# A change to a kernel

A Trainium2 kernel in raw Bass. Each change is traced through the code before it is run; then its result is given, and at the end why.

## The inputs

From the reference program:

~~~python
kernel_name = 'mk_decoder_preln_d1_seqx_r8_6795c0'
~~~

The reference program's inputs, by name, type and shape:

~~~text
x: float32 [128, 64, 128]
ctx_1024: float32 [128, 64, 128]
mask_BxS2_if1: int32 [128, 64]
L0_attn_Wq: float32 [128, 128]
L0_attn_Wk: float32 [128, 128]
L0_attn_Wv: float32 [128, 128]
L0_attn_Wo: float32 [128, 128]
L0_ffn_ln_scale: float32 [128]
L0_ffn_ln_bias: float32 [128]
L0_ffn_gate_w: float32 [8, 128]
L0_ffn_Wg: float32 [8, 128, 256]
L0_ffn_Wu: float32 [8, 128, 256]
L0_ffn_Wd: float32 [8, 256, 128]
L0_ffn_sWg: float32 [128, 256]
L0_ffn_sWu: float32 [128, 256]
L0_ffn_sWd: float32 [256, 128]
~~~

## The kernel

This version passes the check below. Parts that the changes do not touch are left out, as marked.

~~~python
import numpy as np
import concourse.bass as bass
from concourse import mybir
from contextlib import ExitStack
F32 = mybir.dt.float32
BF16 = mybir.dt.bfloat16
F32R = mybir.dt.float32r
I32 = mybir.dt.int32
ALU = mybir.AluOpType
ACT = mybir.ActivationFunctionType
AX = mybir.AxisListType.X
P = 128
SEQS, T, D = 128, 64, 128
TOKENS = SEQS * T
H, DH = 16, 8
HALF = DH // 2
TILES = TOKENS // P
GT = 4
GROUPS = TILES // GT
GS = GT * P // T
GN = GT * P
R, C = 8, 2
# ... lines 23 to 28 left out
SHARED_FROM = GROUPS + 2
BEHIND = 4
RING = 4
E, INTER, TOP = 8, 256, 2
# ... lines 33 to 40 left out
PARTS = (EARLY, GROUPS - EARLY)
PART_TILES = [(TOP * GN * n + E * (P - 1)) // P for n in PARTS]
# ... lines 43 to 45 left out
PART_SPARE = [m - TOP * GT * n for m, n in zip(PART_TILES, PARTS)]
PART_ROWS = [E * r + m * P for r, m in zip(REGIONS, PART_SPARE)]
PART_AT = (0, PART_ROWS[0])
EARLY_SUM, SUM_EVERY = PART_FIRST[1] + UNROLL - 1, 3
ROWS = sum(PART_ROWS)
ROW = D + 2
NOWHERE = 1 << 20
LAG = 6
E_RING = 6
TILE_BITS = 7
C_STEPS = 21
X_FIRST = 4 * GT
# ... lines 58 to 63 stand in the diff
CONST_AT = dict(zip(CONST, np.cumsum([0, *CONST.values()])[:-1].tolist()))
CONST_N = sum(CONST.values())
def shape_constants():
    c = np.zeros((P, CONST_N), np.float32)
# ... lines 68 to 70 left out
    part("ident")[:] = np.eye(P)
    part("late")[:] = np.where((p % T)[:, None] < np.arange(T)[None, :], NEVER, 0.0)
    inv = np.float32(10000.0) ** (-np.arange(HALF, dtype=np.float32) / np.float32(HALF))
    ang = (p % T).astype(np.float32)[:, None] * inv[None, :].astype(np.float32)
    part("cos")[:] = np.cos(ang)
    part("turn")[:] = np.concatenate([-np.sin(ang), np.sin(ang)], axis=1)
    part("row")[:] = (p // DH % RH)[:, None] == np.arange(RH)[None, :]
    part("half")[:] = (p // T)[:, None] == np.arange(C)[None, :]
# ... lines 79 to 81 left out
    n = np.arange(GT * TOP)
    part("place")[:] = p[:, None] + (n // TOP * P + n % TOP * TOKENS)[None, :]
# ... lines 84 to 87 left out
def on(g):
    return not isinstance(g, int) or 0 <= g < GROUPS
def since(g, first):
    return not isinstance(g, int) or g >= first
def decoder_block(nc, x, ctx, mask, wq, wk, wv, wo, ln_scale, ln_bias, gate_w, wg, wu, wd, swg, swu, swd,
                  consts, out):
    routed = nc.dram_tensor("routed", [ROWS, ROW], F32, kind="Internal").ap()
    mixed = nc.dram_tensor("mixed", [TOP * TOKENS, D], F32, kind="Internal").ap()
    with ExitStack() as stack:
        def sb(name, shape, dt=F32):
            room_of[name] = -(-nc.sbuf_base // SB_ALIGN) * SB_ALIGN
            return stack.enter_context(nc.sbuf_tensor(name, shape, dt))
# ... lines 100 to 104 left out
        banks = [pair[:, n * 512:(n + 1) * 512] for pair in (pair_x, pair_y) for n in range(2)]\
            + [stack.enter_context(nc.psum_tensor(f"bank{n}", [P, 512], F32)) for n in range(4, 8)]
        A_O, B_O, FRONT0, FRONT1 = 4, 5, 6, 7
        S_UP, S_O = ((0, 1), (2, 3)), (4, 5)
        F_UP, F_HT, F_X, F_O = (0, 1, 2), (3, 4), 6, (5, 7)
        X = sb("X", [P, TILES, D])
# ... lines 111 to 120 left out
        before = sb("before", [P, P], BF16)
# ... lines 122 to 129 left out
        ident, late, cos, turn, row, halves, order = (
            const(n) for n in ("ident", "late", "cos", "turn", "row", "half", "order"))
# ... lines 132 to 135 left out
        a_xn = sb("a_xn", [P, GT, D])
        a_xnT = sb("a_xnT", [P, GN])
        qk = sb("qk", [P, GT * 2 * D])
        rot = sb("rot", [P, GT * 2 * D])
        phi = sb("phi", [P, GT * 2 * D])
# ... lines 141 to 148 left out
        a_y = sb("a_y", [P, GT, D])
# ... lines 150 to 154 left out
        b_xn = sb("b_xn", [P, GT, D])
        ctxP = sb("ctxP", [P, GT, D])
        ctxD = sb("ctxD", [P, GS, D])
        maskB = sb("maskB", [P, GN], I32)
# ... lines 159 to 164 left out
        ExT = sb("ExT", [P, 2, 2, R // 2, C, T])
        b_rec = sb("b_rec", [P, 2, R * C])
        c_stat = sb("c_stat", [P, GT, 6])
        c_mv = sb("c_mv", [P, GT, 2])
# ... lines 169 to 175 stand in the diff
        c_min = sb("c_min", [P, TOP, GT])
        c_pick = sb("c_pick", [P, TOP, GT, E])
        c_sel = sb("c_sel", [P, GT, E], BF16)
        c_m = sb("c_m", [P, GT])
        c_best = sb("c_best", [P, TOP, GT])
        c_pos = sb("c_pos", [P, GT, E])
        c_hit = sb("c_hit", [P, TOP, GT, E])
        c_at = sb("c_at", [P, GT, TOP])
        c_idx = sb("c_idx", [P, 2, GT, TOP], I32)
        c_place = sb("c_place", [P, GT, TOP])
        c_base = sb("c_base", [P, len(PARTS) * E])
        pad = sb("pad", [P, ROW])
        tick = sb("tick", [P, 2])
        t_cnt = sb("t_cnt", [1, len(PARTS) * E])
        t_int = sb("t_int", [1, len(PARTS) * E], I32)
        t_nt = sb("t_nt", [1, len(PARTS) * E])
# ... lines 192 to 196 left out
        t_pad = sb("t_pad", [1, len(PARTS) * E], I32)
        t_expert = sb("t_expert", [1, TILE_MAX], I32)
        t_row = sb("t_row", [1, TILE_MAX], I32)
# ... lines 200 to 207 left out
        f_x = in_room_of("ExT", "f_x", [P, UNROLL, ROW], F32)
# ... lines 209 to 216 left out
        f_y = in_room_of("Ex", "f_y", [P, UNROLL, D], F32)
        y_in = Cblk[:].rearrange("p m b i c r q e -> p (m b i c r q e)")
        y_in2 = Kblk[:].rearrange("p m s r n -> p (m s r n)")
        names = """w_in x_in0 x_in1 x_in2 con_in s_in ffw_in set_z set_ps set_cp set_ps2 set_d
            a_st a_ag a_pw a_rsd a_xnd a_xnT_ps a_xnTd a_qk_ps a_qkd a_v_ps a_vd a_r2 a_r1 a_mn a_ex a_ph
            a_qT_ps a_kT_ps a_qb a_s a_am a_av a_dn a_rc a_yd a_yT_ps a_yTd a_o a_x1
# ... lines 223 to 235 stand in the diff
        block = stack.enter_context(nc.Block())
        tok = x.rearrange("(t s) k d -> (s k) t d", s=2)
        tok_out = out.rearrange("(t s) k d -> (s k) t d", s=2)
        ctx_v = ctx.rearrange("b k d -> k b d")
        ctx_p = ctx.rearrange("(t s) k d -> (s k) t d", s=2)
        mixed_v = mixed.rearrange("(o t p) d -> o p t d", o=TOP, p=P)
        def group(i):
            return bass.ds(i * GT, GT)
        def steps(step):
            for s in range(-3, GROUPS + BEHIND + 1):
# ... lines 246 to 250 left out
        def s_is_last(s):
            return isinstance(s, int) and s == GROUPS + BEHIND - 1
# ... lines 253 to 265 left out
        def _(sp):
# ... lines 267 to 274 left out
            def load_ctx(j):
                sp.dma_start(ctxP[:, :, :], ctx_p[:, group(j), :]).then_inc(S["b_in"], 16)
                for half in range(2):
                    sp.dma_start(ctxD[half * T:(half + 1) * T, :, :],
                                 ctx_v[:, bass.ds(j * GS, GS), :]).then_inc(S["b_in"], 16)
                sp.dma_start(maskB[:, :], mask[bass.ds(j * GS, GS), :].rearrange("b k -> (b k)")
                             .rearrange("(o n) -> o n", o=1).to_broadcast([P, GN])).then_inc(S["b_in"], 16)
# ... lines 282 to 288 left out
            for at, r, spare in zip(PART_AT, REGIONS, PART_SPARE):
                sp.dma_start(routed[at + E * r:at + E * r + spare * P, :].rearrange("(n p) f -> p n f", p=P),
                             pad[:, :].rearrange("p (o f) -> p o f", o=1).to_broadcast([P, spare, ROW]))\
                    .then_inc(S["t_spare"], 16)
            with sp.Fori(1, GROUPS) as j:
# ... lines 294 to 299 left out
            sp.wait_ge(S["a_s"], NP * GROUPS)
            sp.wait_ge(S["b_s"], NP * GROUPS)
# ... lines 302 to 306 left out
            def pad_lists(part):
                for e in range(E):
# ... lines 309 to 311 left out
                    sp.dma_start(routed[bass.ds(at, P), :], pad[:, :]).then_inc(S["t_padded"], 16)
            def load_tile(n):
                t, u = divmod(n, UNROLL)
                at = sp.value_load(t_row[0:1, n:n + 1], min_val=0, max_val=ROWS - P)
                if t:
                    sp.wait_ge(f_out[u], 16 * t)
                sp.dma_start(f_x[:, u, :], routed[bass.ds(at, P), :]).then_inc(f_in[u], 16)
# ... lines 319 to 328 left out
                sp.dma_start(tok_out[:, group(i), :], X[:, group(i), :]).then_inc(S["y_st"], 16)
            sp.wait_ge(S["t_ch"], 1)
            pad_lists(0)
# ... lines 332 to 339 stand in the diff
            for n in range(UNROLL, TILE_MAX):
                if n == PART_FIRST[1]:
                    sp.wait_ge(S["t_padded"], 16 * E * len(PARTS))
# ... lines 343 to 355 left out
            for i in range(EARLY, GROUPS):
                load_mixed(i)
            sp.wait_ge(S["y_st"], 16 * GROUPS)
        @block.tensor
        def _(pe):
            pe.wait_ge(S["con_in"], 16)
            pe.wait_ge(S["w_in"], 7 * 16)
            for n in range(4):
                pe.transpose(banks[0][:, n * D:(n + 1) * D], a_xn[:, n, :], ident)
            pe.transpose(banks[1][:, 0:E], b_xn[0:E, 0, :], ident[0:E, 0:E]).then_inc(S["set_ps"], 1)
# ... lines 366 to 369 left out
            def a_norm_T(f, d):
# ... lines 371 to 373 left out
                elif since(f, 1):
                    pe.wait_ge(S["a_ph"], 2 * f)
                for t in range(GT):
                    ins = pe.transpose(banks[FRONT0][:, t * P:(t + 1) * P], a_xn[:, t, :], ident)
                ins.then_inc(S["a_xnT_ps"], 1)
            def a_project(f, h):
                if on(h):
                    pe.wait_ge(S["b_cTd"], h + 1)
                elif f >= 1:
                    pe.wait_ge(S["a_ph"], 2 * f)
                pe.wait_ge(S["a_xnTd"], f + 1)
                for m, bank in enumerate((FRONT1, FRONT0)):
                    for t in range(2):
                        n = 2 * m + t
                        ins = pe.matmul(banks[bank][:, t * 2 * D:(t + 1) * 2 * D], a_xnT[:, n * P:(n + 1) * P],
                                        wqkvT[:, 0:2 * D], start=True, stop=True)
                    ins.then_inc(S["a_qk_ps"], 1)
            def a_project_v(f):
                pe.wait_ge(S["a_qkd"], 2 * f + 1)
# ... lines 393 to 407 left out
            def a_q_T(f, h, c):
                pe.wait_ge(S["a_r1"], f + 1)
                pe.wait_ge(S["a_r2"], 2 * f + 2)
# ... lines 411 to 416 left out
                turned_T(FRONT1, 0).then_inc(S["a_qT_ps"], 1)
            def a_k_T(f, h, d):
                if on(d):
                    pe.wait_ge(S["c_read"], d + 1)
                elif on(h):
                    pe.wait_ge(S["a_yTd"], h + 1)
                turned_T(FRONT0, 1).then_inc(S["a_kT_ps"], 1)
            def a_mask_first(a, j):
# ... lines 425 to 431 left out
                for i in range(2):
                    half = slice(i * T, (i + 1) * T)
# ... lines 434 to 436 left out
            def b_mask_first(b, j, par):
# ... lines 438 to 443 left out
                for i in range(2):
                    half = slice(i * T, (i + 1) * T)
# ... lines 446 to 488 left out
            def a_out_T(h, f, d):
                pe.wait_ge(S["a_yd"], 2 * h + 2)
                if on(f):
                    pe.wait_ge(S["a_qkd"], 2 * f + 2)
# ... lines 493 to 507 left out
            def b_ctx_T(h, a):
# ... lines 509 to 513 left out
                for b in range(GS // 2):
                    ins = pe.transpose(banks[FRONT1][:, b * P:(b + 1) * P], ctxP[:, b, :], ident)
                ins.then_inc(S["b_cT_ps"], 1)
            def b_norm_T(h, f):
# ... lines 518 to 520 left out
                for t in range(GT):
                    ins = pe.transpose(banks[FRONT1][:, t * P:(t + 1) * P], b_xn[:, t, :], ident)
                ins.then_inc(S["b_qT_ps"], 1)
            def b_probs_T(b, j, a, a_j):
# ... lines 525 to 529 left out
                for s in range(2):
                    for rp in range(R // 2):
                        ins = pe.transpose(banks[s][:, rp * P:(rp + 1) * P],
                                           Ex[:, j % 2, rp // 2, s, rp % 2 * 2:rp % 2 * 2 + 2, :]
                                           .rearrange("p r n -> p (r n)"), ident)
                ins.then_inc(S["b_eT_ps"], 1)
            def b_values(b, j, par):
# ... lines 537 to 539 left out
                elif j == 0:
                    pe.wait_ge(S["b_cb"], 4 * b + 4)
                    if since(b, 1):
                        pe.wait_ge(S["b_yd"], 2 * b)
                for n in range(R):
                    i, c, r = n // RH, n // 2 % C, n % 2
                    at = j % 2 * H * E9 + n * 2 * E9
# ... lines 547 to 550 left out
                                        start=True, stop=True)
                ins.then_inc(S["b_av"], 1)
            def c_norm_T(c, h, par):
                pe.wait_ge(S["c_xf"], GT * c + GT)
# ... lines 555 to 561 stand in the diff
                    pe.wait_ge(S["a_ph"], 2 * f + 2)
                elif on(d):
                    pe.wait_ge(S["c_read"], d + 1)
                pe.wait_ge(S["c_xfTd"], c + 1)
# ... lines 566 to 569 left out
            def c_positions(d, h):
# ... lines 571 to 576 left out
                for t in range(GT - 1):
                    later = GT - 1 - t
                    pe.matmul(bank[:, (t + 1) * E:GT * E], ones[:, :],
                              c_sel[:, t:t + 1, :].to_broadcast([P, later, E]), start=False, stop=False,
# ... lines 581 to 584 left out
                ins.then_inc(S["c_ps"], 1)
            def s_up(i):
                if i == 0:
                    pe.wait_ge(S["s_in"], 3 * 16)
                    pe.wait_ge(S["w_lo"], 1)
                    pe.wait_ge(S["a_yd"], 2 * GROUPS)
                    pe.wait_ge(S["b_eTd"], NP * GROUPS)
# ... lines 592 to 601 left out
            def s_down(i):
# ... lines 603 to 605 left out
                else:
                    pe.wait_ge(S["b_yd"], 2 * GROUPS)
                for t in range(GT):
                    for c in range(CH):
                        ins = pe.matmul(banks[S_O[i % 2]][:, t * D:(t + 1) * D], s_h[:, i % 2, c, t * P:(t + 1) * P],
                                        shared_down_w[:, c, :], start=(c == 0), stop=(c == CH - 1))
                ins.then_inc(S["s_dn"], 1)
            def step(s, par):
                f, a, h, b, c, d = s + 1, s, s - 1, s - 2, s - 3, s - BEHIND
                odd = 1 - par
# ... lines 616 to 659 left out
            pe.wait_ge(S["s_ac"], GROUPS)
# ... lines 661 to 663 left out
            def tile_T(t, u):
# ... lines 665 to 668 left out
                pe.transpose(banks[F_X][:, 0:P], f_x[:, u, 0:D], ident).then_inc(S["f_xT_ps"], 1)
# ... lines 670 to 712 left out
        def _(act):
            act.wait_ge(S["set_ps"], 1)
            act.copy(wqkvT[:, :], banks[0][:, 0:3 * D]).then_inc(S["set_cp"], 1)
            act.copy(woT[:, :], banks[0][:, 3 * D:4 * D]).then_inc(S["set_cp"], 1)
            act.wait_ge(S["set_ps2"], 1)
            act.mul(gate_sum[:, :], banks[1][:, E:2 * E], -1.0).then_inc(S["set_cp"], 1)
            def normalise(i, src, rs, nm, dst, s_rs, s_xn):
                act.wait_ge(s_rs, i + 1)
                for t in range(GT):
                    act.activation(dst(t), src(t), ACT.Identity, bias=nm[:, t:t + 1], scale=rs[:, t:t + 1]).then_inc(s_xn, 1)
            def x_tile(i):
                return lambda t: X[:, bass.ds(i * GT + t, 1), :].rearrange("p o d -> p (o d)")
# ... lines 725 to 728 left out
            def a_norm_evac(f):
                act.wait_ge(S["a_xnT_ps"], f + 1)
                act.copy(a_xnT[:, :], banks[FRONT0][:, :]).then_inc(S["a_xnTd"], 1)
            def a_qk_evac(f):
                if since(f, 1):
                    act.wait_ge(S["a_ph"], 2 * f)
                for m, bank in enumerate((FRONT1, FRONT0)):
                    act.wait_ge(S["a_qk_ps"], 2 * f + m + 1)
                    act.copy(qk[:, m * GN:(m + 1) * GN], banks[bank][:, :]).then_inc(S["a_qkd"], 1)
            def a_v_evac(f, par):
# ... lines 739 to 743 left out
                for c in range(C):
                    rows = slice(c * T, (c + 1) * T)
                    act.copy(Vblk[rows, par, :, :, c, 0:DH],
                             banks[FRONT1][rows, :].rearrange("p (b r e) -> p b r e", r=R, e=DH))\
                        .then_inc(S["a_vd"], 1)
            def a_exp(f):
                for m, (bank, s_T) in enumerate(((FRONT1, S["a_qT_ps"]), (FRONT0, S["a_kT_ps"]))):
# ... lines 751 to 755 left out
            def a_out_evac(h):
                act.wait_ge(S["a_yT_ps"], h + 1)
                act.copy(a_yT[:, :], banks[FRONT0][:, :]).then_inc(S["a_yTd"], 1)
            def a_mask(a, j):
                act.wait_ge(S["a_s"], NP * a + j + 1)
                if since(a, 1) or j >= 2:
# ... lines 762 to 764 left out
            def b_context(h, par, i):
                act.wait_ge(S["b_in"], B_LOADS * 16 * (h + 1))
                if since(h, 2):
                    act.wait_ge(S["b_av"], NP * (h - 1))
                src = ctxD[:, :, :].rearrange("p b (i r q e) -> p i q b r e", i=2, q=2, e=DH)
                for q in range(2):
                    act.activation(Cblk[:, par, :, i, :, :, q, 0:DH].rearrange("p b c r e -> p b (c r) e"), src[:, i, q],
                                   ACT.Copy, scale=halves[:, q:q + 1])\
                        .then_inc(S["b_cb"], 1)
            def b_norm(h):
                if since(h, 1):
                    act.wait_ge(S["b_qT_ps"], h)
                normalise(h, x_tile(h), b_rs, b_nm, lambda t: b_xn[:, t, :], S["b_rsd"], S["b_xnd"])
            def b_norm_evac(h, par):
                act.wait_ge(S["b_qT_ps"], h + 1)
                if since(h, 2):
                    act.wait_ge(S["b_s"], NP * (h - 1))
                act.copy(Qt[:, par, :], banks[FRONT1][:, :]).then_inc(S["b_qcd"], 1)
# ... lines 783 to 786 left out
            def b_probs_evac(b, j):
                act.wait_ge(S["b_eT_ps"], NP * b + j + 1)
                if since(b, 1) or j >= 2:
# ... lines 790 to 804 stand in the diff
                    act.activation(c_e[:, t, :], c_p[:, t, :], ACT.Exp, scale=-1.0, bias=c_min[:, 0, t:t + 1]).then_inc(S["c_ex"], 1)
            def s_high(i):
                if i >= 2:
                    act.wait_ge(S["s_up"], CH * (i - 1))
                else:
                    act.wait_ge(S["a_ph"], 2 * GROUPS)
                act.wait_ge(S["c_xfTd"], i + 1)
                act.copy(s_x_hi[:, i % 2, :], xfT[:, i * GN:(i + 1) * GN]).then_inc(S["s_xh"], 1)
# ... lines 813 to 818 left out
            def step(s, par):
                e, f, a, h, b, c, d = s + 2, s + 1, s, s - 1, s - 2, s - 3, s - BEHIND
                odd = 1 - par
                for k in range(GS):
# ... lines 823 to 827 left out
                    if k == 5 and on(c):
                        c_norm_evac(c, odd)
# ... lines 830 to 837 left out
                    if k == 3 and on(c):
                        c_norm(c, odd)
                    if k == 5 and on(f):
                        a_exp(f)
                    if k == 7 and on(h):
                        b_norm_evac(h, odd)
# ... lines 844 to 847 left out
                    if k == 7 and on(c):
                        c_second_row(c, odd)
                    if shared_of(s, k) + 1 in range(GROUPS):
                        s_high(shared_of(s, k) + 1)
                    if shared_of(s, k) in range(GROUPS):
# ... lines 853 to 860 left out
            act.wait_ge(S["s_ac"], GROUPS)
            def tile_T_evac(t, u):
# ... lines 863 to 866 left out
                act.copy(f_xT_hi[:, u % 3, :], banks[F_X][:, 0:P]).then_inc(S["f_xTd"], 1)
# ... lines 868 to 870 left out
            def tile_end(t, u):
                act.wait_ge(S["f_dn"], t * UNROLL + u + 1)
                act.activation(f_y[:, u, :], banks[F_O[(t * UNROLL + u) % 2]][:, 0:D], ACT.Copy, scale=f_x[:, u, D:D + 1]).then_inc(S["f_yd"], 1)
# ... lines 874 to 883 left out
        def _(pool):
# ... lines 885 to 895 left out
            rows = row.rearrange("p (s r o) -> p s r o", s=1, o=1).to_broadcast([P, 2, RH, T])
            def rsqrt(i, mv, rs, nm, s_ag, s_pw, s_rs, s_xn):
                pool.wait_ge(s_ag, GT * i + GT)
                if since(i, 1):
                    pool.wait_ge(s_xn, GT * i)
                pool.tensor_tensor(rs[:, :], mv[:, :, 1], epsilon[:, :], ALU.add).then_inc(s_pw, 1)
                pool.tensor_tensor(nm[:, :], mv[:, :, 0], minus_one[:, :], ALU.mult).then_inc(s_pw, 1)
# ... lines 903 to 905 left out
                pool.tensor_tensor(nm[:, :], nm[:, :], rs[:, :], ALU.mult).then_inc(s_rs, 1)
            def c_variance(c):
                pool.wait_ge(S["c_rsd"], c + 1)
                pool.tensor_tensor(c_rs2[:, :], c_mv[:, :, 1], c_rs[:, :], ALU.mult).then_inc(S["c_v1"], 1)
                pool.wait_ge(S["c_v1"], c + 1)
                pool.tensor_tensor(c_rs2[:, :], c_rs2[:, :], c_rs[:, :], ALU.mult).then_inc(S["c_v2"], 1)
# ... lines 912 to 915 left out
            def build(dst, src, j):
                both = src[:, 2 * j * T:2 * (j + 1) * T].rearrange("p (s r n) -> p s r n", s=2, r=1)
                return pool.tensor_tensor(dst[:, j, :, :, :], both.to_broadcast([P, 2, RH, T]), rows, ALU.mult)
            def a_block(g, j, par):
                if j == 0:
                    pool.wait_ge(S["a_ph"], 2 * g + 1)
                if since(g, 1):
                    pool.wait_ge(S["a_s"], NP * (g - 1) + j + 1)
                build(Qblk, qT[:, par, :], j).then_inc(S["a_qb"], 1)
            def b_block(g, j, par):
                if j == 0:
                    pool.wait_ge(S["b_cTd"], g + 1)
                if since(g, 1):
                    pool.wait_ge(S["b_s"], NP * (g - 1) + j + 1)
                build(Kblk, ctxT[:, par, :], j).then_inc(S["b_kb"], 1)
# ... lines 931 to 959 stand in the diff
                pool.wait_ge(S["a_vd"], C * GROUPS)
                pool.tensor_copy(shared_up_hi[:, :, :], shared_up_w[:, :, :]).then_inc(S["w_hi"], 1)
                pool.wait_ge(S["w_hi"], 1)
                pool.tensor_tensor(shared_up_lo[:, :, :], shared_up_w[:, :, :], shared_up_hi[:, :, :], ALU.subtract)\
                    .then_inc(S["w_lo"], 1)
            def split_weights(e):
                pool.wait_ge(S["ffw_in"], (2 + CH) * 16)
                pool.wait_ge(S["s_up"], CH * (WUP_N // GN))
                pool.tensor_copy(wup_hi[:, e, :, :], wup[:, e]).then_inc(S["w_hi"], 1)
                pool.wait_ge(S["w_hi"], e + 2)
                pool.tensor_tensor(wup_lo[:, e, :, :], wup[:, e], wup_hi[:, e, :, :], ALU.subtract).then_inc(S["w_lo"], 1)
# ... lines 971 to 988 stand in the diff
                    if k == 3 and on(e) and not s_before(s, -1):
# ... lines 990 to 1004 stand in the diff
                        for n in range(max(3 * (k - 2), 0), min(3 * (k - 1), E)):
                            split_weights(n)
            pool.wait_ge(S["set_z"], SET_ZERO - 1)
            rsqrt(0, a_mv, a_rs, a_nm, S["a_ag"], S["a_pw"], S["a_rsd"], S["a_xnd"])
            pool.wait_ge(S["con_in"], 16)
            for m in range(2):
                for c in range(C):
                    mark = halves[:, c:c + 1].rearrange("p (a o) -> p a o", o=1)
                    pool.tensor_copy(Vblk[:, m, :, :, c, DH], mark.to_broadcast([P, GS, R]))
                    for q in range(2):
                        mark = halves[:, q:q + 1].rearrange("p (a o) -> p a o", o=1)
                        ins = pool.tensor_copy(Cblk[:, m, :, :, c, :, q, DH],
                                               mark.rearrange("p (b i) r -> p b i r", i=1).to_broadcast([P, GS, 2, RH // 2]))
            ins.then_inc(S["set_z"], 1)
            steps(step)
            def tile_scatter(t, u):
                pool.wait_ge(S["f_yd"], t * UNROLL + u + 1)
                pool.indirect_dma_start(mixed[:, :],
                                        bass.IndirectOffsetOnAxis(ap=f_x[:, u, D + 1:D + 2].bitcast(I32), axis=0),
                                        f_y[:, u, :], None, bounds_check=TOP * TOKENS - 1, oob_is_err=False)\
# ... lines 1025 to 1031 left out
        def _(dve):
            def statistics(i, src, stat, mv, s_st, s_ag, s_rs):
                for t in range(GT):
                    dve.bn_stats(stat[:, t, :], src(t)).then_inc(s_st, 1)
                dve.wait_ge(s_st, GT * i + GT)
                if since(i, 1):
# ... lines 1038 to 1040 left out
            def x_tile(i):
                return lambda t: X[:, bass.ds(i * GT + t, 1), :].rearrange("p o d -> p (o d)")
            def a_statistics(f):
                dve.wait_ge(S["x_in2" if since(f, X_FIRST // GT) else "x_in1" if f else "x_in0"], 16)
                statistics(f, x_tile(f), a_stat, a_mv, S["a_st"], S["a_ag"], S["a_rsd"])
            def a_rotate(f):
                dve.wait_ge(S["a_qkd"], 2 * f + 2)
                n = GT * 2 * H * 2
                dve.tensor_tensor(rot[:, :].rearrange("p (n f) -> p n f", f=HALF),
                                  qk[:, :].rearrange("p (n f) -> p n f", f=HALF),
                                  cos.rearrange("p (o f) -> p o f", o=1).to_broadcast([P, n, HALF]), ALU.mult)\
                    .then_inc(S["a_r1"], 1)
            def a_feature(f, par):
                dve.wait_ge(S["a_ex"], f + 1)
                if since(f, 2):
# ... lines 1056 to 1060 left out
            def a_divide(g, m):
# ... lines 1062 to 1069 left out
                dve.tensor_tensor(a_y[:, 2 * m:2 * m + 2, :].rearrange("p t (n e) -> p t n e", e=DH), num[:, :, :, 0:DH],
                                  a_rec[:, :, :].rearrange("p t (n o) -> p t n o", o=1).to_broadcast([P, 2, H, DH]),
                                  ALU.mult).then_inc(S["a_yd"], 1)
# ... lines 1073 to 1097 left out
            def b_divide(g, m):
# ... lines 1099 to 1103 left out
                dve.tensor_tensor(quotient, quotient,
                                  b_rec[:, :, :].rearrange("p t (n o) -> p t n o", o=1).to_broadcast([P, 2, H, DH]),
                                  ALU.mult).then_inc(S["b_qt"], 1)
                dve.wait_ge(S["b_qt"], 2 * g + m + 1)
                xs = X[:, bass.ds(g * GT + 2 * m, 2), :].rearrange("p t (n e) -> p t n e", e=DH)
# ... lines 1109 to 1111 left out
            def c_statistics(c):
                statistics(c, x_tile(c), c_stat, c_mv, S["c_st"], S["c_ag"], S["c_rsd"])
            def per_token(v):
                return v.rearrange("p (t o) -> p t o", o=1).to_broadcast([P, GT, E])
            def per_expert(v):
                return v.rearrange("p (o e) -> p o e", o=1).to_broadcast([P, GT, E])
            def c_chain(c):
                def chain(ins, n):
                    ins.then_inc(S["c_ch"], 1)
                    dve.wait_ge(S["c_ch"], C_STEPS * c + n)
                return chain
            hit = c_hit[:, 0, :, :]
            def c_softmax(c):
                chain = c_chain(c)
# ... lines 1126 to 1128 left out
                chain(dve.tensor_tensor(c_p[:, :, :], logits, per_token(c_rs2[:, :]), ALU.mult), 1)
                chain(dve.tensor_tensor(c_p[:, :, :], per_expert(gate_sum[:, :]), c_p[:, :, :], ALU.subtract), 2)
                chain(dve.tensor_reduce(c_min[:, 0, :], c_p[:, :, :], AX, ALU.min), 3)
            def c_pick_of(src, n, chain, at):
                chain(dve.tensor_tensor(hit, src, per_token(c_min[:, n, :]), ALU.is_equal), at)
                chain(dve.tensor_tensor(hit, hit, per_expert(order), ALU.mult), at + 1)
                chain(dve.tensor_reduce(c_m[:, :], hit, AX, ALU.max), at + 2)
                chain(dve.tensor_tensor(c_pick[:, n, :, :], per_expert(order), per_token(c_m[:, :]), ALU.is_equal), at + 3)
            def c_first(d):
                chain = c_chain(d)
                c_pick_of(c_p[:, :, :], 0, chain, 4)
                chain(dve.scalar_tensor_tensor(c_t[:, :, :], c_pick[:, 0, :, :], TAKEN, c_p[:, :, :], ALU.mult, ALU.add), 8)
            def c_second(d):
                chain = c_chain(d)
                chain(dve.tensor_reduce(c_min[:, 1, :], c_t[:, :, :], AX, ALU.min), 9)
                c_pick_of(c_t[:, :, :], 1, chain, 10)
                dve.tensor_tensor(c_sel[:, :, :], c_pick[:, 0, :, :], c_pick[:, 1, :, :], ALU.add).then_inc(S["c_seld"], 1)
            def c_weights(d, par):
                chain = c_chain(d)
                dve.wait_ge(S["c_ex"], GT * d + GT)
                chain(dve.tensor_reduce(c_m[:, :], c_e[:, :, :], AX, ALU.add), 14)
                chain(dve.tensor_tensor(c_hit[:, :, :, :], c_pick[:, :, :, :],
                                        c_e[:, :, :].rearrange("p (o t) e -> p o t e", o=1).to_broadcast([P, TOP, GT, E]),
                                        ALU.mult), 15)
                chain(dve.tensor_reduce(c_best[:, :, :], c_hit[:, :, :, :], AX, ALU.add), 16)
# ... lines 1154 to 1162 stand in the diff
                dve.wait_ge(S["c_ps"], d + 1)
                bank = banks[FRONT0]
                lists = int(d >= EARLY) * E
                base = c_base[:, lists:lists + E]
                dve.tensor_tensor(c_pos[:, :, :], bank[:, 0:GT * E].rearrange("p (t e) -> p t e", e=E),
                                  per_expert(base), ALU.add).then_inc(S["c_posd"], 1)
                dve.wait_ge(S["c_posd"], d + 1)
                dve.tensor_tensor(base, base, bank[:, GT * E:(GT + 1) * E], ALU.add).then_inc(S["c_read"], 1)
                dve.tensor_tensor(c_hit[:, :, :, :], c_pick[:, :, :, :],
                                  c_pos[:, :, :].rearrange("p (o t) e -> p o t e", o=1).to_broadcast([P, TOP, GT, E]),
                                  ALU.mult).then_inc(S["c_hitd"], 1)
                dve.wait_ge(S["c_hitd"], d + 1)
                dve.tensor_reduce(c_at[:, :, :].rearrange("p t n -> p n t"), c_hit[:, :, :, :], AX, ALU.add)\
                    .then_inc(S["c_atd"], 1)
                dve.wait_ge(S["c_atd"], d + 1)
                dve.tensor_copy(c_idx[:, par, :, :], c_at[:, :, :]).then_inc(S["c_idxd"], 1)
            links = [0]
            def link(ins):
                links[0] += 1
                ins.then_inc(S["t_ch"], 1)
                dve.wait_ge(S["t_ch"], links[0])
            by_list = [1, len(PARTS), E, E]
            def tiles_per_expert():
                dve.wait_ge(S["c_read"], GROUPS)
# ... lines 1187 to 1192 left out
                link(dve.tensor_tensor(t_sq[:, :, :, :], upto.to_broadcast(by_list),
                                       t_nt[:, :].rearrange("p (n o e) -> p n o e", n=len(PARTS), o=1).to_broadcast(by_list),
                                       ALU.mult))
                link(dve.tensor_reduce(t_end[:, :].rearrange("p (n a) -> p n a", n=len(PARTS)), t_sq[:, :, :, :], AX, ALU.add))
            def tiles(stage):
                for part, (first, count) in enumerate(zip(PART_FIRST, PART_TILES)):
# ... lines 1199 to 1201 left out
                    def by_list_of(v):
                        return v[:, part * E:(part + 1) * E].rearrange("p (o e) -> p o e", o=1).to_broadcast(by_tile)
                    if stage == 0:
                        tile_n = const("tile")[0:1, here].rearrange("p (n o) -> p n o", o=1)
                        link(dve.tensor_tensor(ge, tile_n.to_broadcast(by_tile), by_list_of(t_end), ALU.is_ge))
                        link(dve.tensor_reduce(t_e[:, here], ge, AX, ALU.add))
                    elif stage == 1:
                        link(dve.tensor_tensor(ge, ge, by_list_of(t_nt), ALU.mult))
                        link(dve.tensor_reduce(t_st[:, here], ge, AX, ALU.add))
                    else:
                        link(dve.tensor_tensor(t_st[:, here], const("tile_row")[0:1, here], t_st[:, here], ALU.subtract))
                        link(dve.tensor_scalar(t_st[:, here], t_st[:, here], float(P), None, ALU.mult))
                        link(dve.scalar_tensor_tensor(t_row[:, here], t_e[:, here], float(REGIONS[part]), t_st[:, here],
                                                      ALU.mult, ALU.add))
# ... lines 1216 to 1223 left out
            def s_hidden(i):
                for c in range(CH):
                    dve.wait_ge(S["s_si"], i * CH + c + 1)
                    dve.tensor_tensor(s_h[:, i % 2, c, :], s_sg[:, c, :], banks[S_UP[c][1]][:, :], ALU.mult)\
# ... lines 1228 to 1233 left out
            def step(s, par):
                e, f, a, h, b, c, d = s + 2, s + 1, s, s - 1, s - 2, s - 3, s - BEHIND
                odd = 1 - par
# ... lines 1237 to 1285 left out
            dve.memset(pad[:, D + 1:D + 2].bitcast(I32), NOWHERE).then_inc(S["set_d"], 1)
            dve.wait_ge(S["con_in"], 16)
            dve.tensor_copy(before[:, :], const("before")).then_inc(S["set_d"], 1)
            dve.tensor_copy(never[:, :, :], late.rearrange("p (o n) -> p o n", o=1).to_broadcast([P, C, T]))\
                .then_inc(S["set_d"], 1)
            dve.tensor_tensor(query[:, :], ident[:, 0:T], ident[:, T:2 * T], ALU.add).then_inc(S["set_d"], 1)
# ... lines 1292 to 1295 left out
            dve.tensor_scalar(gateT[:, :], banks[1][:, 0:E], lnp[:, 0:1], None, ALU.mult).then_inc(S["set_d"], 1)
            dve.tensor_scalar(rot[:, P:P + E], banks[1][:, 0:E], lnp[:, 1:2], None, ALU.mult).then_inc(S["set_d"], 1)
# ... lines 1298 to 1306 left out
            def hidden(t, u):
                dve.wait_ge(S["f_si"], t * UNROLL + u + 1)
                dve.tensor_tensor(f_h[:, u % 3, :], f_sg[:, u % 3, :], banks[F_UP[u % 3]][:, INTER:2 * INTER],
                                  ALU.mult).then_inc(S["f_hd"], 1)
# ... lines 1311 to 1355 left out
~~~

## The check

Each version is built for the chip and then run in the instruction-level simulator with its race detector on. The run must end, and the outputs must be finite and agree with the reference within bounds. A version can fail by a data race, a semaphore race, a deadlock, NaN or inf, wrong values, a read of memory that it has not written, or a refusal by the build. The simulator fills memory that was never written with NaN and refuses most reads of bytes that still belong to an earlier tile.

## Change 1, to the kernel above

~~~diff
--- before.py
+++ after.py
@@ -58,6 +58,7 @@
 B_LOADS = 4
 SET_ZERO, SET_DVE = 10, 8
 Y_RING = 4
+C_RING = 3
 SB_ALIGN = 32
 CONST = {"ident": P, "late": T, "cos": HALF, "turn": C * HALF, "row": RH, "half": C, "order": E, "before": P,
          "region": len(PARTS) * E, "place": GT * TOP, "upto": E * E, "tile": TILE_MAX, "tile_row": TILE_MAX}
@@ -169,7 +170,7 @@
         c_rs = sb("c_rs", [P, GT])
         c_nm = sb("c_nm", [P, GT])
         c_rs2 = sb("c_rs2", [P, GT])
-        c_row = sb("c_row", [P, 2, GT, TOP, ROW])
+        c_row = sb("c_row", [P, C_RING, GT, TOP, ROW])
         c_p = sb("c_p", [P, GT, E])
         c_t = sb("c_t", [P, GT, E])
         c_e = sb("c_e", [P, GT, E])
@@ -223,13 +224,13 @@
             b_st b_ag b_pw b_rsd b_xnd b_qT_ps b_qcd b_in b_cT_ps b_cTd b_bi b_kb b_cb b_s b_mx b_sb
             b_e b_eT_ps b_eTd b_av b_rc b_qt b_yd
             c_st c_ag c_pw c_rsd c_xf c_cp c_v1 c_v2 c_ve2 c_rsd2 c_xfT_ps c_xfTd c_lg_ps c_ch c_ex c_seld
-            c_ps c_posd c_hitd c_atd c_read c_idxd c_tick c_sc0 c_sc1
+            c_ps c_posd c_hitd c_atd c_read c_idxd c_tick c_sc0 c_sc1 c_sc2
             t_ch t_done t_spare t_padded
             s_xh s_xl s_up s_si s_hd s_dn s_ac
             f_xT_ps f_xTd f_xTl w_hi w_lo f_up f_si f_hd f_hT_ps f_hTd f_dn f_yd
             y_ad y_sum y_st""".split()
         S = {n: stack.enter_context(nc.semaphore(n)) for n in names}
-        c_sc = [S["c_sc0"], S["c_sc1"]]
+        c_sc = [S["c_sc0"], S["c_sc1"], S["c_sc2"]]
         f_in = [stack.enter_context(nc.semaphore(f"f_in{u}")) for u in range(UNROLL)]
         f_out = [stack.enter_context(nc.semaphore(f"f_out{u}")) for u in range(UNROLL)]
         y_ld = [stack.enter_context(nc.semaphore(f"y_ld{u}")) for u in range(Y_RING)]
@@ -332,8 +333,8 @@
             sp.wait_ge(S["t_done"], 1)
             sp.wait_ge(S["t_padded"], 16 * E)
             sp.wait_ge(S["t_spare"], 16 * len(PARTS))
-            for m in range(2):
-                sp.wait_ge(c_sc[m], 16 * GT * TOP * (GROUPS // 2))
+            for m in range(C_RING):
+                sp.wait_ge(c_sc[m], 16 * GT * TOP * len(range(m, GROUPS, C_RING)))
             for n in range(UNROLL):
                 load_tile(n)
             pad_lists(1)
@@ -555,7 +556,7 @@
                 if on(h):
                     pe.wait_ge(S["a_x1"], h + 1)
                 for t in range(GT):
-                    ins = pe.transpose(banks[FRONT1][:, t * P:(t + 1) * P], c_row[:, par, t, 0, 0:D], ident)
+                    ins = pe.transpose(banks[FRONT1][:, t * P:(t + 1) * P], c_row[:, c % C_RING, t, 0, 0:D], ident)
                 ins.then_inc(S["c_xfT_ps"], 1)
             def c_logits(c, f, d):
                 if on(f):
@@ -790,15 +791,15 @@
                     act.wait_ge(S["b_av"], NP * b + j - 1)
                 act.copy(ExT[:, j % 2].rearrange("p s r c q -> p (s r c q)"), pair_x[:, :]).then_inc(S["b_eTd"], 1)
             def c_norm(c, par):
-                if since(c, 2):
-                    act.wait_ge(c_sc[par], 16 * TOP * GT // 2 * (c - par))
-                normalise(c, x_tile(c), c_rs, c_nm, lambda t: c_row[:, par, t, 0, 0:D], S["c_rsd"], S["c_xf"])
+                if since(c, C_RING):
+                    act.wait_ge(c_sc[c % C_RING], 16 * TOP * GT * (c // C_RING))
+                normalise(c, x_tile(c), c_rs, c_nm, lambda t: c_row[:, c % C_RING, t, 0, 0:D], S["c_rsd"], S["c_xf"])
             def c_norm_evac(c, par):
                 act.wait_ge(S["c_xfT_ps"], c + 1)
                 act.copy(xfT[:, c * GN:(c + 1) * GN], banks[FRONT1][:, :]).then_inc(S["c_xfTd"], 1)
             def c_second_row(c, par):
                 act.wait_ge(S["c_xf"], GT * c + GT)
-                act.copy(c_row[:, par, :, 1, 0:D], c_row[:, par, :, 0, 0:D]).then_inc(S["c_cp"], 1)
+                act.copy(c_row[:, c % C_RING, :, 1, 0:D], c_row[:, c % C_RING, :, 0, 0:D]).then_inc(S["c_cp"], 1)
             def c_exp(c):
                 act.wait_ge(S["c_ch"], C_STEPS * c + 3)
                 for t in range(GT):
@@ -931,29 +932,28 @@
             def b_bias(h, par):
                 pool.tensor_scalar(bias[:, par, :], maskB[:, :], 0.0, MASKED, ALU.is_equal, ALU.mult)\
                     .then_inc(S["b_bi"], 1)
-            def a_rope(f):
-                pool.wait_ge(S["a_qkd"], 2 * f + 2)
-                if since(f, 1):
-                    pool.wait_ge(S["a_kT_ps"], f)
+            def a_rope(f, half):
+                if half == 0:
+                    pool.wait_ge(S["a_qkd"], 2 * f + 2)
+                    if since(f, 1):
+                        pool.wait_ge(S["a_kT_ps"], f)
                 src = qk[:, :].rearrange("p (n s f) -> p n s f", s=2, f=HALF)
                 dst = phi[:, :].rearrange("p (n s f) -> p n s f", s=2, f=HALF)
-                for half in range(2):
-                    pool.tensor_tensor(dst[:, :, half, :], src[:, :, 1 - half, :],
-                                       turn[:, half * HALF:(half + 1) * HALF].rearrange("p (o f) -> p o f", o=1)
-                                       .to_broadcast([P, GT * 2 * H, HALF]),
-                                       ALU.mult).then_inc(S["a_r2"], 1)
-            def c_scatter(d, par, t):
-                if t == 0:
+                pool.tensor_tensor(dst[:, :, half, :], src[:, :, 1 - half, :],
+                                   turn[:, half * HALF:(half + 1) * HALF].rearrange("p (o f) -> p o f", o=1)
+                                   .to_broadcast([P, GT * 2 * H, HALF]),
+                                   ALU.mult).then_inc(S["a_r2"], 1)
+            def c_scatter(d, par, t, n):
+                if t == 0 and n == 0:
                     pool.wait_ge(S["c_idxd"], d + 1)
                     pool.wait_ge(S["c_cp"], d + 1)
                     pool.wait_ge(S["c_ch"], C_STEPS * d + C_STEPS)
                     if since(d, 1):
                         pool.wait_ge(S["c_tick"], d)
                     carry_wait(1).then_inc(S["c_tick"], 1)
-                for n in range(TOP):
-                    pool.indirect_dma_start(routed[:, :], bass.IndirectOffsetOnAxis(ap=c_idx[:, par, t, n:n + 1], axis=0),
-                                            c_row[:, par, t, n, :], None, bounds_check=ROWS - 1, oob_is_err=False)\
-                        .then_inc(c_sc[par], 16)
+                pool.indirect_dma_start(routed[:, :], bass.IndirectOffsetOnAxis(ap=c_idx[:, par, t, n:n + 1], axis=0),
+                                        c_row[:, d % C_RING, t, n, :], None, bounds_check=ROWS - 1, oob_is_err=False)\
+                    .then_inc(c_sc[d % C_RING], 16)
             def split_shared_weights():
                 pool.wait_ge(S["s_in"], 3 * 16)
                 pool.wait_ge(S["a_xnT_ps"], GROUPS)
@@ -971,18 +971,31 @@
             def step(s, par):
                 e, f, a, h, b, c, d = s + 2, s + 1, s, s - 1, s - 2, s - 3, s - BEHIND
                 odd = 1 - par
+                between = on(d - 1) and not s_is_last(s - 1)
+                scattered = on(d) and not s_is_last(s)
                 for k in range(GS):
-                    if k in (0, 2) and on(a):
-                        a_block(a, 2 + k // 2, par)
+                    if k == 0 and on(a):
+                        a_block(a, 2, par)
+                    if k == 0 and between:
+                        c_scatter(d - 1, odd, 1, 1)
                     if k == 0 and on(b):
                         b_block(b, 3, par)
-                    if k == 2 and on(f):
-                        a_rope(f)
+                    if k == 0 and between:
+                        c_scatter(d - 1, odd, 2, 0)
+                    if k == 0 and on(a):
+                        a_block(a, 3, par)
+                    if k == 0 and between:
+                        c_scatter(d - 1, odd, 2, 1)
+                    for half in range(2):
+                        if k == 2 and on(f):
+                            a_rope(f, half)
+                        if k == 2 and between:
+                            c_scatter(d - 1, odd, 3, half)
                     if k == 2 and on(c):
                         rsqrt(c, c_mv, c_rs, c_nm, S["c_ag"], S["c_pw"], S["c_rsd"], S["c_xf"])
                     if k == 4 and on(c):
                         c_variance(c)
-                    if k in (3, 5, 7) and on(h):
+                    if k in (3, 5) and on(h):
                         b_block(h, k // 2 - 1, odd)
                     if k == 3 and on(h):
                         b_bias(h, odd)
@@ -990,15 +1003,19 @@
                         rsqrt(e, a_mv, a_rs, a_nm, S["a_ag"], S["a_pw"], S["a_rsd"], S["a_xnd"])
                     if k == 5 and on(h):
                         rsqrt(h, b_mv, b_rs, b_nm, S["b_ag"], S["b_pw"], S["b_rsd"], S["b_xnd"])
-                    if k in (6, 7) and on(f):
-                        a_block(f, k - 6, odd)
-                    if k < 2 and on(d - 1) and not s_is_last(s - 1):
-                        c_scatter(d - 1, odd, k + 2)
-                    if s_is_last(s):
-                        for t in range(GT if k == 1 else 0):
-                            c_scatter(d, par, t)
-                    elif k >= 6 and on(d):
-                        c_scatter(d, par, k - 6)
+                    for n in range(2):
+                        if k == 6 and on(f):
+                            a_block(f, n, odd)
+                        if k == 6 and scattered:
+                            c_scatter(d, par, 0, n)
+                    if k == 7 and on(h):
+                        b_block(h, 2, odd)
+                    if k == 7 and scattered:
+                        c_scatter(d, par, 1, 0)
+                    if k == 1 and s_is_last(s):
+                        for t in range(GT):
+                            for n in range(TOP):
+                                c_scatter(d, par, t, n)
                     if isinstance(s, int) and s == GROUPS and k == GS - 1:
                         split_shared_weights()
                     if s_is_last(s):
@@ -1154,9 +1171,9 @@
                 chain(dve.scalar_tensor_tensor(c_m[:, :], c_m[:, :], TOP_EPS, c_best[:, 0, :], ALU.mult, ALU.add), 17)
                 chain(dve.tensor_tensor(c_m[:, :], c_m[:, :], c_best[:, 1, :], ALU.add), 18)
                 chain(dve.reciprocal(c_m[:, :], c_m[:, :]), 19)
-                dve.tensor_tensor(c_row[:, par, :, :, D].rearrange("p t n -> p n t"), c_best[:, :, :],
+                dve.tensor_tensor(c_row[:, d % C_RING, :, :, D].rearrange("p t n -> p n t"), c_best[:, :, :],
                                   c_m[:, :].rearrange("p (o t) -> p o t", o=1).to_broadcast([P, TOP, GT]), ALU.mult)
-                chain(dve.tensor_copy(c_row[:, par, :, :, D + 1:ROW].bitcast(I32).rearrange("p t n o -> p t (n o)"),
+                chain(dve.tensor_copy(c_row[:, d % C_RING, :, :, D + 1:ROW].bitcast(I32).rearrange("p t n o -> p t (n o)"),
                                       c_place[:, :, :]), 20)
                 chain(dve.tensor_scalar(c_place[:, :, :], c_place[:, :, :], float(GN), None, ALU.add), C_STEPS)
             def c_index(d, par):
~~~

### Trace

1. Hunks in order.
 - Constants: `C_RING = 3`.
 - Buffers: `c_row` goes from 2 to 3 slots.
 - Semaphores: `c_sc2` is added and `c_sc` has three entries.
 - SP: the end waits go over three semaphores with `len(range(m, GROUPS, C_RING))`.
 - PE: `c_norm_T` reads slot `c % C_RING`.
 - ACT: `c_norm` and `c_second_row` use that slot; `c_norm` waits on the new ring.
 - Pool functions: `a_rope` takes one half per call; `c_scatter` takes one `(t, n)` per call.
 - Pool `step`: `a_block`, `b_block`, `a_rope` and the scatters are interleaved anew.
 - DVE: the weight and place columns go to slot `d % C_RING`.

2. Sizes. `TILES` = 8192/128 = 64, `GROUPS` = 16. A `c_row` slot is 4·2·130·4 = 4160 bytes per partition, so growth is 4160 bytes. Many allocations are left out, so the total cannot be formed. One more semaphore stays below the 256 on the core that the Trainium skill's overview gives, of which some are reserved; the printed list is under 150 names plus the few rings.

3. Are the indices Python integers? `steps` runs `for s in range(-3, GROUPS + BEHIND + 1)`, that is -3 to 20. `c_index` already uses `int(d >= EARLY)`. `c % C_RING` and `c // C_RING` are therefore plain integers.

4. Ring arithmetic. Each group issues GT·TOP = 8 scatters with 16 each, so 128 per use. `c_norm(c)` waits `16 * TOP * GT * (c // C_RING)` on `c_sc[c % C_RING]`.
 - c=3: slot 0, 128, which is group 0.
 - c=8: slot 2, 256, groups 2 and 5.
 - c=15: slot 0, 640, groups 0, 3, 6, 9, 12.
 Can a later group's increments fill an earlier count? Group c scatters only after `c_cp`, which follows `c_norm(c)`, which follows the wait. Every wait asks for the full sum of what was issued, so partial DMA counts cannot meet it. At the end m=0 gives 6 uses (768), m=1 and m=2 give 5 (640): 16 groups in all. This closes.

5. Slot agreement. ACT writes `c_row[:, c % C_RING, t, 0, 0:D]`; PE reads the same slot; `c_second_row` copies inside it; DVE writes columns D and D+1 with `d % C_RING`; the scatter reads `c_row[:, d % C_RING, t, n, :]`. Are all 130 columns written in slot 2 before the first scatter? The first scatter waits `c_cp` d+1, and `c_ch` at `C_STEPS * d + C_STEPS`. Step 20 of that chain is the place copy, and the weight write precedes it. The weight write has no increment of its own, but it precedes two more DVE instructions on the same queue with completion waits; this part keeps its form and only the slot changes. Row 1 comes from `c_cp`, row 0 through `c_xf` before it. Closed.

6. Scatter coverage. For group d, step s=d+4 issues (0,0) and (0,1) at k=6 and (1,0) at k=7. Step s+1 issues (1,1), (2,0), (2,1) at k=0 and (3,0), (3,1) at k=2. That is eight, each once. The waits sit in `if t == 0 and n == 0`, the first of the eight in Pool order. First trip: s=4, d=0; `between` is false as d-1=-1. Middle, s=10: d=6 and the remainder of 5. Last: s=18 starts d=14; s=19 has `scattered` false, issues all eight of 15 at k=1, and finishes 14 at k=0 and k=2. At s=20 `on(15)` holds, yet `not s_is_last(19)` is false, so nothing repeats.
 At s=19 the tail of 14 follows 15. Different `c_idx` slots (0 and 1), `c_row` slots (2 and 0) and semaphores keep them apart. `c_tick` sees 15's wait of 15 with 15 increments behind it.

7. Block order and deadlock. `a_block(a, 3)` moves from k=2 to k=0. It waits `a_s` at 4(a-1)+4, all of group a-1, which belongs to the step before. `a_block(f, 1)` moves ahead of `b_block(h, 2)` and waits `a_s` at 4a+2, the second score of the current a, whose block was made a step earlier. Does that score need `b_block(h, 2)`? That block belongs to h, which becomes b in the next step, so not by the names printed; the PE schedule is left out. The scatter's waits stay between `a_block(f, 0)` and `a_block(f, 1)`, as before. `b_block(h, 0)` and `(h, 1)` stay at k=3 and 5. No cycle is visible.

8. `a_rope`: half 0 keeps both waits, and half 1 follows it on Pool. Each half increments `a_r2` once, so 2f+2 is still reached. When `between` is false the `half` loop still calls both. The halves write disjoint columns of `phi`. A scatter between them touches neither.

9. What else leaned on the old `c_norm(c)` wait for group c-2? `c_idx` has only two slots: `c_index(d)` writes `c_idx[:, par]` while group d-2 used the same slot as indices. Formerly `c_norm(d)` waited for all of d-2's scatters, and `c_index(d)` follows it. Now `c_norm(d)` waits for d-3. Is the index read of d-2 still ordered? On Pool the last scatter of d-2 is (3,1) at k=2 of step d+3, and the next line is `rsqrt(c, ...)` with c=d. Its `c_rsd` feeds `c_norm(d)`, logits, softmax, `c_sel`, `c_ps`, then `c_index(d)`. So the issue of each d-2 scatter precedes the overwrite through Pool's program order. The Trainium skill's DMA page says descriptors of a GpSimd DMA are computed on the Q7 cores, so the indices are consumed in building descriptors, not by the later data movement. That page does not state when an indirect DMA reads its index operand. If that read is charged to the transfer, completion is needed.

10. Is completion ordered by another route? `c_norm(d+1)`, ACT k=3 of step d+4, waits for d-2's scatters. `c_norm_T(d+1)` on PE waits for its `c_xf`. If PE runs that before `c_positions(d, h)`, `c_ps` for d follows the completion too. The PE step order is left out (616 to 659), so this cannot be settled. The Pool route of step 9 holds for the index read at issue.

11. The `c_row` data read by the transfer itself is covered by completion, through step 4. `c_place`, `c_at` and `c_pos` are not read by any printed DMA. The SP loads of `routed` follow all three final waits.

12. Weighing. Ring counts, slots, coverage and Pool order close. The riskiest access is the two-slot `c_idx` overwrite, closed by `rsqrt(c, c_mv, c_rs, c_nm, ...)` following scatter (3,1), provided the index read belongs to the Pool issue. A data race there is the main residual possibility; space is the lesser one. The forecast is a pass.

Verdict before the run: it passes the check (chance of passing: 71 in 100).

### Result

The version failed with a data race.

~~~text
RaceCondition: Single-core race (core 0)
WRITE(c_idx) without proper synchronization with prior op READ(c_idx) that updates c_sc1 to 528, but this WRITE only waited on c_sc1 >= 512.
Prior Instruction I-20395 :  PL DMACopy out=[dt.float32@routed_set:[[130, 69376], [1, 130]]] in=[dt.float32@c_row_set+1040:[[3120, 128], [1, 130]], dt.int32@c_idx_set+8:[[16, 128], [1, 1]], R[Pool_val_69375_20393]] queue=qPoolDynamic mode=Copy oob_is_err=False cce_op=AluOpType.bypass single_packet=False ant_dge_precooked=False  update:S[c_sc1]+=16
Current Instruction I-23533 : DVE TensorCopy wait:S[c_atd]>=16 out=[dt.int32@c_idx_set+8:[[16, 128], [1, 8]]] in=[dt.float32@c_at_set:[[8, 128], [1, 8]]]  update:S[c_idxd]++1
~~~

## Trying a fix

`c_atd` >= 16 marks the DVE write of `c_idx` as d=15, slot 1. The READ is the scatter (0,0) of group 13: groups 1, 4, 7 and 10 bring `c_sc1` to 512, its 16 to 528. The DVE had only the 512 that `c_norm(13)` waited for. `16 * TOP * GT * (c // C_RING)` now asks for group c-3, while `c_idx` still has two slots, so `c_index(d)` needs group d-2 complete; Pool issue order is not enough. Below d=15, `c_norm(d+1)` likely supplies this through the left-out PE order; no `c_norm(16)` exists. While `c_idx` has two slots, the repair must supply completion of d-2 before the copy. A wait there leaves the loosened `c_norm` alone and takes no space, unlike a third `c_idx` slot. `c_row` already matches its ring.

~~~diff
--- before.py
+++ after.py
@@ -1193,4 +1193,6 @@
                     .then_inc(S["c_atd"], 1)
                 dve.wait_ge(S["c_atd"], d + 1)
+                if since(d, 2):
+                    dve.wait_ge(c_sc[(d - 2) % C_RING], 16 * TOP * GT * ((d - 2) // C_RING + 1))
                 dve.tensor_copy(c_idx[:, par, :, :], c_at[:, :, :]).then_inc(S["c_idxd"], 1)
             links = [0]
~~~

For d=15 the wait is `c_sc1` >= 640, all eight scatters of group 13. They were issued before `rsqrt` of group 15 on Pool, so no cycle arises. Group d+1 increments the same semaphore only after `c_index(d+1)`, behind this wait, so the count is safe. No bytes or semaphores are added. The remaining risk is a second fault in the later expert phase or in the left-out schedules, which the stop at group 15 could have hidden. Chance of passing: 90 in 100.

The patched version passed the check.

The run confirms that awaiting all of group d-2, 640 on `c_sc1` at d = 15, closes the race; the patched version was not run on a chip. The patch cures the fault and keeps the change. It gives up writing the new indices while the transfers of group d-2 are still open; a third `c_idx` slot is another place to mend, and it would need only group d-3 complete, which `c_norm(d)` already awaits, so completion of d-2 is needed only while there are two slots. That `c_norm(d+1)` covers earlier groups rests on left-out PE lines.

## Why change 1 failed

The rule comes from the message: in the check, the read of the index tile by an indirect DMA ends with the DMA's semaphore update, not at its issue on Pool. In the kernel before, `c_norm(15)` waited `16 * TOP * GT // 2 * (c - par)` = 64·14 = 896, which covers all of group 13.

Chip harm is unclear: the Trainium skill's DMA page has Q7 cores build descriptors, which suggests an early index read.

The trace in hindsight. Step 9 found the right buffer and the lost wait, then step 12 closed it with "provided the index read belongs to the Pool issue". That proviso was assumed. The index is an operand of an instruction that signals only through `.then_inc(c_sc[d % C_RING], 16)`, and the race detector holds the read open until that increment.

Step 10 named the alternative, `c_norm(d+1)`, and left it open on the PE order. It was never run for the last trip: `on` requires `g < GROUPS` with `GROUPS` = 16, so the printed lines show this route absent for the final group whatever PE does. The ring arithmetic of step 4 holds for `c_row`.

To carry over. When a ring is deepened and its reuse wait loosened, list every other buffer that the same wait protected, here the index tile of the indirect DMA, and for this check count its reads as open until the DMA's semaphore. Test any substitute ordering on the last trip, where the next group's wait does not exist.
